# A change to a kernel

A Trainium2 kernel in Tile for eight cores. Each change is traced through the code before it is run; then its result is given, and at the end why.

## The inputs

From the reference program:

~~~python
kernel_name = 'mk_recurrent_d1_jaxref_r8_1856e0'
~~~

The reference program's inputs, by name, type and shape, before any split over the cores:

~~~text
L0_attn_x: bfloat16 [2, 1024, 512]
L0_attn_w_qkv: bfloat16 [1536, 512]
L0_attn_b_qkv: bfloat16 [1536]
L0_attn_w_out: bfloat16 [512, 512]
L0_attn_b_out: bfloat16 [512]
L0_ffn_w_gate: bfloat16 [8, 170, 64]
L0_ffn_w_up: bfloat16 [8, 170, 64]
L0_ffn_w_down: bfloat16 [8, 64, 170]
~~~

## The kernel

This version passes the check below.

~~~python
import numpy as np
import ml_dtypes
import concourse.bass as bass
import concourse.tile as tile
from concourse import mybir
from concourse.masks import make_identity
BF = mybir.dt.bfloat16
F32 = mybir.dt.float32
AF = mybir.ActivationFunctionType
ALU = mybir.AluOpType
AX = mybir.AxisListType
def input_shard_spec():
    return {"L0_attn_x": ("core_a", None, None)}
def _oct_struct():
    triples = [(1, 2, 3), (1, 4, 5), (1, 7, 6), (2, 4, 6), (2, 5, 7), (3, 4, 7), (3, 6, 5)]
    s = np.zeros((8, 8, 8), np.int64)
    s[0, 0, 0] = 1
    for i in range(1, 8):
        s[0, i, i] = 1
        s[i, 0, i] = 1
        s[i, i, 0] = -1
    for a, b, c in triples:
        for x, y, z in ((a, b, c), (b, c, a), (c, a, b)):
            s[x, y, z] = 1
            s[y, x, z] = -1
    return s
OCT = _oct_struct()
def _sign(i, k):
    return int(OCT[i ^ k, i, k])
def _tables():
    bf = ml_dtypes.bfloat16
    pos = np.arange(1024, dtype=np.float64)
    kal = np.zeros((4, 5, 4, 2, 1024), np.float32)
    qal = np.zeros((4, 5, 4, 2, 1024), np.float32)
    for r in range(4):
        for g in range(2):
            for j in range(4):
                v = (2.0 ** (-(8 * r + 2 * j + g + 1) / 4.0)) * pos
                a1 = v.astype(bf).astype(np.float64)
                a2 = (v - a1).astype(bf).astype(np.float64)
                a3 = (v - a1 - a2).astype(bf).astype(np.float64)
                kal[r, 0, j, g] = 1.0
                kal[r, 1, j, g] = a1
                kal[r, 2, j, g] = a2
                kal[r, 3, j, g] = a3
                kal[r, 4, j, g] = 1.0
                qal[r, 1:4, j, g] = 1.0
                qal[r, 4, j, g] = -v
    signs = np.zeros((128, 4), np.float32)
    for v, (s0, s1) in enumerate(((1, 1), (1, -1), (-1, 1), (-1, -1))):
        signs[:64, v] = s0
        signs[64:, v] = s1
    mk = np.zeros((128, 2, 128), np.float32)
    for p in range(128):
        mk[p, 0, p + 1 :] = -1e30
        mk[p, 1, :p] = -1e30
    return kal.astype(bf), qal.astype(bf), signs, mk.astype(bf)
VAR = {(1, 1): 0, (1, -1): 1, (-1, 1): 2, (-1, -1): 3}
def kernel(tc, ins, outs):
    nc = tc.nc
    x = ins["L0_attn_x"]
    wqkv = ins["L0_attn_w_qkv"]
    bqkv = ins["L0_attn_b_qkv"]
    wout = ins["L0_attn_w_out"]
    bout = ins["L0_attn_b_out"]
    wg, wu, wd = ins["L0_ffn_w_gate"], ins["L0_ffn_w_up"], ins["L0_ffn_w_down"]
    out = outs[0]
    kal_np, qal_np, signs_np, mk_np = _tables()
    t_kal = nc.inline_tensor(kal_np, name="t_kal")
    t_qal = nc.inline_tensor(qal_np, name="t_qal")
    t_signs = nc.inline_tensor(signs_np, name="t_signs")
    t_mk = nc.inline_tensor(mk_np, name="t_mk")
    groups = [list(range(8))]
    with (
        tc.sbuf_pool(name="const", bufs=1) as cp,
        tc.sbuf_pool(name="work", bufs=2) as wp,
        tc.sbuf_pool(name="pexp", bufs=6) as pp,
        tc.psum_pool(name="ps_s", bufs=5) as ps_s,
        tc.psum_pool(name="ps_o", bufs=1) as ps_o,
        tc.psum_pool(name="ps_m", bufs=2) as ps_m,
    ):
        pid = nc.sync.partition_id()
        r4 = pid % 4
        gpid = nc.gpsimd.partition_id()
        gr4 = gpid % 4
        tb4 = nc.tensor.partition_id() // 4 * 4
        xt = cp.tile([128, 8, 512], BF, name="xt")
        xv = x[0].rearrange("(t p) d -> p t d", p=128)
        nc.sync.dma_start(out=xt[:, 0:2], in_=xv[:, 0:2])
        nc.scalar.dma_start(out=xt[:, 2:4], in_=xv[:, 2:4])
        nc.sync.dma_start(out=xt[:, 4:6], in_=xv[:, 4:6])
        nc.scalar.dma_start(out=xt[:, 6:8], in_=xv[:, 6:8])
        wq3 = cp.tile([128, 3, 512], BF, name="wq3")
        nc.sync.dma_start(
            out=wq3[:], in_=wqkv.rearrange("(k r) c -> r k c", k=3)[bass.ds(r4 * 128, 128)]
        )
        b3 = cp.tile([128, 3, 1], BF, name="b3")
        nc.sync.dma_start(
            out=b3[:], in_=bqkv.rearrange("(k r o) -> r k o", k=3, o=1)[bass.ds(r4 * 128, 128)]
        )
        mk = cp.tile([128, 2, 128], BF, name="mk")
        nc.sync.dma_start(out=mk[:], in_=t_mk[:])
        ident = cp.tile([128, 128], BF, name="ident")
        eps = cp.tile([128, 1], F32, name="eps")
        nc.gpsimd.memset(eps[:], 1e-5)
        warm = cp.tile([128, 1], F32, name="warm")
        nc.scalar.activation(warm[:], eps[:], AF.Sqrt)
        make_identity(nc, ident[:])
        kaug = cp.tile([128, 2, 1024], BF, name="kaug")
        nc.gpsimd.memset(kaug[:].rearrange("p g q -> p (g q)").bitcast(F32), 0.0)
        qp = cp.tile([128, 2, 4, 1024], BF, name="qp")
        nc.gpsimd.memset(qp[:].rearrange("p g j q -> p (g j q)").bitcast(F32), 0.0)
        nc.gpsimd.dma_start(
            out=kaug[0:20], in_=t_kal[bass.ds(gr4, 1)].rearrange("o r j g q -> (o r j) g q")
        )
        for j in range(4):
            nc.gpsimd.dma_start(
                out=qp[j : 17 + j : 4, :, j],
                in_=t_qal[bass.ds(gr4, 1)].rearrange("o r j g q -> (o r) j g q")[:, j],
            )
        wgu = cp.tile([85, 2, 2, 8, 64], BF, name="wgu")
        for m, w in enumerate((wg, wu)):
            for h in range(2):
                nc.sync.dma_start(out=wgu[:, m, h], in_=w.rearrange("j (h p) d -> h p j d", h=2)[h])
        wdn = cp.tile([128, 4, 170], BF, name="wdn")
        nc.sync.dma_start(out=wdn[:], in_=wd.rearrange("(t j) d o -> (j d) t o", j=2))
        signs = cp.tile([128, 4], F32, name="signs")
        nc.sync.dma_start(out=signs[:], in_=t_signs[:])
        ones_f = cp.tile([128, 128], F32, name="ones_f")
        nc.gpsimd.memset(ones_f[:], 1.0)
        ones_r = cp.tile([128, 128], BF, name="ones_r")
        nc.gpsimd.memset(ones_r[:], 0.0)
        nc.gpsimd.memset(ones_r[0:1, :], 1.0)
        mt = cp.tile([128, 8, 2, 128], BF, name="mt")
        nc.gpsimd.memset(mt[:].rearrange("p t g c -> p (t g c)").bitcast(F32), 0.0)
        vv = cp.tile([128, 8, 8, 18], BF, name="vv")
        nc.gpsimd.memset(vv[:, :, :, 16:18], 1.0)
        zeros = cp.tile([128, 128], BF, name="zeros")
        nc.gpsimd.memset(zeros[:], 0.0)
        bias = cp.tile([128, 4], F32, name="bias")
        def st_tile(shape, dt):
            return ps_s.tile(shape, dt, name="st", tag="s")
        def s_tile(shape, dt):
            return ps_s.tile(shape, dt, name="s", tag="s")
        def m_tile(shape, dt):
            return ps_m.tile(shape, dt, name="m", tag="m")
        rr = [0]
        def h_tile(shape, dt):
            rr[0] ^= 1
            return (s_tile if rr[0] else st_tile)(shape, dt)
        mv = cp.tile([128, 8, 2], F32, name="mv")
        rstd = cp.tile([128, 8], F32, name="rstd")
        nmr = cp.tile([128, 8], F32, name="nmr")
        xn = cp.tile([128, 8, 512], BF, name="xn")
        xnT = cp.tile([128, 4, 1024], BF, name="xnT")
        xoT = cp.tile([128, 4, 4, 256], BF, name="xoT")
        def ln_stats(ts):
            for t in ts:
                st6 = wp.tile([128, 6], F32, name="st6", tag="st6", bufs=4)
                nc.vector.bn_stats(out=st6[:], in_=xt[:, t])
                nc.vector.bn_aggr(out=mv[:, t], in_=st6[:])
            a, b = ts[0], ts[-1] + 1
            sd = wp.tile([128, b - a], F32, name="sd", tag="sd")
            nc.scalar.activation(sd[:], mv[:, a:b, 1], AF.Sqrt, bias=eps[:])
            return sd
        def ln_norm(ts, sd):
            a, b = ts[0], ts[-1] + 1
            nc.vector.reciprocal(rstd[:, a:b], sd[:])
            nc.vector.scalar_tensor_tensor(
                out=nmr[:, a:b], in0=mv[:, a:b, 0], scalar=-1.0, in1=rstd[:, a:b], op0=ALU.mult, op1=ALU.mult
            )
            for t in ts:
                nc.vector.tensor_scalar(
                    xn[:, t], xt[:, t], rstd[:, t : t + 1], nmr[:, t : t + 1], op0=ALU.mult, op1=ALU.add
                )
        def xT(t):
            ps = s_tile([128, 2, 4, 128], BF)
            for u in range(2):
                for c in range(4):
                    nc.tensor.transpose(ps[:, u, c], xn[:, t + u, 128 * c : 128 * c + 128], ident[:])
            return ps
        wqkT = cp.tile([128, 2, 4, 128], BF, name="wqkT")
        wvT = cp.tile([128, 4, 128], BF, name="wvT")
        def weight_turns():
            perm = ident[:].rearrange("p (j g d) -> p g d j", j=4, g=2)
            for kind in (1, 0):
                ps = h_tile([128, 4, 128], F32)
                for c in range(4):
                    nc.tensor.matmul(
                        ps[:, c].rearrange("p (g d j) -> p g d j", g=2, j=4), wq3[:, kind, 128 * c : 128 * c + 128], perm,
                        start=True, stop=True,
                    )
                nc.scalar.copy(wqkT[:, kind], ps[:])
            permc = cp.tile([128, 128], BF, name="permc")
            nc.vector.tensor_copy(permc[:].rearrange("p (g d j) -> p g d j", g=2, j=4), perm)
            ps = h_tile([128, 2], F32)
            nc.tensor.matmul(ps[:], permc[:], b3[:, 0:2].rearrange("p k o -> p (k o)"), start=True, stop=True)
            nc.scalar.copy(bias[:, 0:2], ps[:])
            nc.scalar.mul(bias[:, 3:4], ps[:, 0:1], 0.25)
            nc.gpsimd.tensor_copy(bias[:, 2:3], b3[:, 2])
            ps = h_tile([128, 4, 128], BF)
            for c in range(4):
                nc.tensor.transpose(ps[:, c], wq3[:, 2, 128 * c : 128 * c + 128], ident[:])
            nc.scalar.copy(wvT[:], ps[:])
        qd = cp.tile([128, 2, 1024], BF, name="qd")
        def proj_k(hf):
            cs = slice(512 * hf, 512 * hf + 512)
            ps = h_tile([128, 512], F32)
            for c in range(4):
                nc.tensor.matmul(ps[:], wqkT[:, 1, c], xnT[:, c, cs], start=(c == 0), stop=(c == 3))
            for g in range(2):
                gs = slice(64 * g, 64 * g + 64)
                nc.scalar.activation(kaug[64:128, g, cs], ps[gs], AF.Identity, bias=bias[gs, 1:2])
        def proj_q(hf):
            cs = slice(512 * hf, 512 * hf + 512)
            ps = h_tile([128, 512], F32)
            for c in range(4):
                nc.tensor.matmul(ps[:], wqkT[:, 0, c], xnT[:, c, cs], start=(c == 0), stop=(c == 3))
            for g in range(2):
                gs = slice(64 * g, 64 * g + 64)
                if hf == 1 and g == 0:
                    nc.scalar.activation(qd[64:128, g, cs], ps[gs], AF.Identity, bias=bias[gs, 3:4], scale=0.25)
                else:
                    nc.vector.tensor_scalar(
                        qd[64:128, g, cs], ps[gs], bias[gs, 0:1], 0.25, op0=ALU.add, op1=ALU.mult
                    )
            for j in range(4):
                eng = (nc.sync, nc.gpsimd)[j % 2]
                eng.dma_start(out=qp[64 + j : 128 : 4, :, j, cs], in_=qd[64 + j : 128 : 4, :, cs])
        def proj_v(hf):
            ps = h_tile([128, 4, 128], F32)
            for u in range(4):
                t = 4 * hf + u
                for c in range(4):
                    nc.tensor.matmul(
                        ps[:, u], xnT[:, c, 128 * t : 128 * t + 128], wvT[:, c], start=(c == 0), stop=(c == 3)
                    )
            nc.scalar.copy(
                vv[:, 4 * hf : 4 * hf + 4, :, 0:16], ps[:].rearrange("p u (h d) -> p u h d", h=8)
            )
        def turn(t, eng):
            ps = xT(t)
            eng(xnT[:, :, 128 * t : 128 * t + 256].rearrange("p c (u q) -> p u c q", u=2), ps[:])
        def own_dma(hf):
            nc.sync.dma_start(
                out=xoT[:, :, 0, 128 * hf : 128 * hf + 128], in_=xnT[:, :, bass.ds(512 * hf + r4 * 128, 128)]
            )
        sums = cp.tile([128, 3], F32, name="sums")
        nc.gpsimd.memset(sums[:], 0.0)
        junk = cp.tile([128, 1024], BF, name="junk")
        mean = cp.tile([128, 3], F32, name="mean")
        thr = cp.tile([128, 3], F32, name="thr")
        nthr = cp.tile([128, 3], F32, name="nthr")
        prod = cp.tile([128, 2], F32, name="prod")
        zhalf = prod[:, 1:2]
        tgu = cp.tile([85, 2, 2, 512], BF, name="tgu")
        wgu_f = wgu[:].rearrange("p m h j d -> p m h (j d)")
        tdn = cp.tile([128, 4, 170], BF, name="tdn")
        tT = cp.tile([128, 4, 2, 2, 170], BF, name="tT")
        aD = cp.tile([85, 2, 4, 512], BF, name="aD")
        woT = cp.tile([128, 4, 512], BF, name="woT")
        def ternary(dst, src, m, np_):
            tmp = wp.tile(list(src.shape), BF, name="tern", tag="tern")
            nc.vector.tensor_scalar(tmp[:], src, nthr[0:np_, m : m + 1], None, op0=ALU.is_lt)
            nc.vector.scalar_tensor_tensor(
                out=dst, in0=src, scalar=thr[0:np_, m : m + 1], in1=tmp[:], op0=ALU.is_gt, op1=ALU.subtract
            )
        def absum(m):
            if m < 2:
                nc.scalar.activation(
                    junk[0:85], wgu[:, m].rearrange("p h j d -> p (h j d)"), AF.Abs, accum_out=sums[0:85, m : m + 1]
                )
                return
            nc.scalar.activation(
                junk[:, 0:680], wdn[:].rearrange("p t o -> p (t o)"), AF.Abs, accum_out=sums[:, 2:3]
            )
        def scales():
            ps = m_tile([128, 3], F32)
            nc.tensor.matmul(ps[:], ones_f[:], sums[:], start=True, stop=True)
            nc.vector.tensor_scalar(mean[:], ps[:], 1.0 / 87040.0, None, op0=ALU.mult)
            nc.vector.tensor_scalar(thr[:], mean[:], 0.5, None, op0=ALU.mult)
            nc.vector.tensor_scalar(nthr[:], mean[:], -0.5, None, op0=ALU.mult)
            nc.vector.tensor_mul(prod[:, 0:1], mean[:, 0:1], mean[:, 1:2])
            nc.vector.scalar_tensor_tensor(
                out=prod[:, 1:2], in0=prod[:, 0:1], scalar=0.25, in1=mean[:, 2:3], op0=ALU.mult, op1=ALU.mult
            )
        def variants(tt):
            ts = slice(128 * tt, 128 * tt + 128)
            for v in range(1, 4):
                nc.gpsimd.tensor_scalar(
                    xoT[:, :, v, ts], xoT[:, :, 0, ts], signs[:, v : v + 1], 1.0, op0=ALU.mult, op1=ALU.mult
                )
        def prep_gu(m):
            ps = m_tile([128, 4, 2, 86], BF)
            for jp in range(4):
                for h in range(2):
                    nc.tensor.transpose(
                        ps[:, jp, h, 0:85], tgu[:, m, h, 128 * jp : 128 * jp + 128], ident[0:85, 0:85]
                    )
            nc.scalar.copy(tT[:, :, 0, m].rearrange("p j (h o) -> p j h o", h=2), ps[:, :, :, 0:85])
            nc.sync.dma_start(out=tT[0:64, :, 1, m], in_=tT[64:128, :, 0, m])
            nc.gpsimd.dma_start(out=tT[64:128, :, 1, m], in_=tT[0:64, :, 0, m])
        def prep_wo(c2):
            ps = m_tile([128, 2, 4, 128], BF)
            for u in range(2):
                c = 2 * c2 + u
                for t in range(4):
                    nc.tensor.transpose(ps[:, u, t], wo[:, t, 128 * c : 128 * c + 128], ident[:])
            nc.scalar.copy(woT[:, 2 * c2 : 2 * c2 + 2], ps[:].rearrange("p u t c -> p u (t c)"))
        def prep_dn():
            ps = m_tile([85, 2, 4, 128], BF)
            for h in range(2):
                for t in range(4):
                    nc.tensor.transpose(ps[:, h, t], tdn[:, t, 85 * h : 85 * h + 85], ident[:])
            psf = ps[:].rearrange("p h t c -> p h (t c)")
            nc.vector.tensor_copy(aD[:, :, 0], psf)
            nc.scalar.mul(aD[:, :, 1], psf, -1.0)
            nc.gpsimd.tensor_copy(aD[:, :, 2:4], aD[:, :, 0:2])
        engs = {mybir.EngineType.PE, mybir.EngineType.Activation, mybir.EngineType.DVE}
        manual = tc.manual_schedule(engines=engs)
        manual.__enter__()
        sd0 = ln_stats([0, 1])
        sd1 = ln_stats([2, 3])
        ln_norm([0, 1], sd0)
        ln_norm([2, 3], sd1)
        weight_turns()
        turn(0, nc.scalar.copy)
        sd2 = ln_stats([4, 5])
        turn(2, nc.vector.tensor_copy)
        absum(0)
        absum(1)
        sd3 = ln_stats([6, 7])
        ln_norm([4, 5], sd2)
        ln_norm([6, 7], sd3)
        own_dma(0)
        variants(0)
        wo = cp.tile([128, 4, 512], BF, name="wo")
        nc.sync.dma_start(out=wo[:], in_=wout.rearrange("(t p) c -> p t c", p=128))
        xo = cp.tile([128, 2, 512], BF, name="xo")
        for h in range(2):
            nc.sync.dma_start(out=xo[:, h], in_=x[0, bass.ds(512 * h + r4 * 128, 128), :])
        bo = cp.tile([128, 512], BF, name="bo")
        nc.gpsimd.memset(bo[:].bitcast(F32), 0.0)
        nc.sync.dma_start(out=bo[0:1, :], in_=bout.rearrange("(o c) -> o c", o=1))
        proj_k(0)
        proj_q(0)
        absum(2)
        turn(4, nc.vector.tensor_copy)
        proj_v(0)
        scales()
        turn(6, nc.scalar.copy)
        ternary(tgu[:, 0], wgu_f[:, 0], 0, 85)
        proj_k(1)
        ternary(tgu[:, 1], wgu_f[:, 1], 1, 85)
        proj_q(1)
        prep_gu(0)
        own_dma(1)
        variants(1)
        nc.scalar.activation(warm[:], rstd[:, 7:8], AF.Exp)
        gout = cp.tile([128, 2, 512], F32, name="gout")
        hbs = [cp.tile([128, 8, 170], BF, name=f"hb{t}") for t in range(2)]
        hTs = [cp.tile([85, 16, 128], BF, name=f"hT{t}") for t in range(2)]
        def gate(tt, k):
            ps = m_tile([128, 2, 170], F32)
            for c in range(4):
                J = (2 * c) ^ k
                v = VAR[(_sign(2 * c, k), _sign(2 * c + 1, k))]
                nc.tensor.matmul(
                    ps[:], xoT[:, c, v, 128 * tt : 128 * tt + 128], tT[:, J // 2, J % 2],
                    start=(c == 0), stop=(c == 3),
                )
            th = wp.tile([128, 170], F32, name="th", tag="th")
            nc.scalar.activation(th[:], ps[:, 0], AF.Tanh, scale=thr[:, 0:1])
            gu = wp.tile([128, 2, 170], F32, name="gu", tag="gu")
            nc.scalar.copy(gu[:], ps[:])
            pr = wp.tile([128, 170], F32, name="pr", tag="pr")
            nc.gpsimd.tensor_mul(pr[:], gu[:, 0], gu[:, 1])
            pt_ = wp.tile([128, 170], F32, name="pt_", tag="pt_")
            nc.gpsimd.tensor_mul(pt_[:], pr[:], th[:])
            nc.gpsimd.tensor_add(hbs[tt][:, k], pt_[:], pr[:])
        def hturn(tt, q):
            ps = m_tile([85, 8, 128], BF)
            for u in range(8):
                nc.tensor.transpose(
                    ps[:, u], hbs[tt][:].rearrange("p k (h o) -> p (k h) o", h=2)[:, 8 * q + u], ident[:]
                )
            nc.vector.tensor_copy(hTs[tt][:, 8 * q : 8 * q + 8], ps[:])
        def down(tt, kk):
            ps = m_tile([128, 128], F32)
            n = 0
            for i in range(8):
                k0, k1 = 2 * kk, 2 * kk + 1
                j0, j1 = i ^ k0, i ^ k1
                b0 = j0 + (0 if _sign(i, k0) > 0 else 8)
                b1 = j1 + (0 if _sign(i, k1) > 0 else 8)
                while b1 < b0:
                    b1 += 16
                for h in range(2):
                    rhs = aD[:, h].rearrange("p s c -> p (s c)")
                    step = b1 - b0
                    rhs = rhs.rearrange("p (b d) -> p b d", d=64)[:, b0 : b1 + 1 : step]
                    nc.tensor.matmul(
                        ps[:].rearrange("p (a d) -> p a d", a=2), hTs[tt][:, 2 * i + h], rhs,
                        start=(n == 0), stop=(n == 15),
                    )
                    n += 1
            tz = wp.tile([128, 128], F32, name="tz", tag="tz")
            nc.scalar.activation(tz[:], ps[:], AF.Tanh, scale=zhalf)
            zc = wp.tile([128, 128], F32, name="zc", tag="zc")
            nc.scalar.mul(zc[:], ps[:], zhalf)
            nc.gpsimd.tensor_mul(tz[:], tz[:], zc[:])
            nc.gpsimd.tensor_add(gout[:, tt, 128 * kk : 128 * kk + 128], tz[:], zc[:])
        def ffn_pieces():
            P = [(gate, 0, k) for k in range(6)] + [(hturn, 0, 0)] + [(gate, 0, 6), (gate, 0, 7)]
            P += [(gate, 1, 0), (prep_dn,), (hturn, 0, 1), (gate, 1, 1), (prep_wo, 0), (gate, 1, 2), (prep_wo, 1)]
            P += [(gate, 1, 3), (gate, 1, 4), (gate, 1, 5), (gate, 1, 6), (hturn, 1, 0), (gate, 1, 7), None]
            P += [(hturn, 1, 1)] + [(down, t, kk) for t in (1, 0) for kk in range(4)]
            return P
        osend = [cp.tile([128, 8, 128], BF, name=f"osend{h}") for h in range(2)]
        orecv = [cp.tile([128, 8, 128], BF, name=f"orecv{h}") for h in range(2)]
        def s_banks(c):
            if c == 0:
                return [[(0, 0, 128, 0), (1, 0, 256, 128)]]
            if c == 1:
                return [[(0, 0, 384, 0)], [(1, 0, 512, 0)]]
            if c == 2:
                return [[(0, 0, 512, 0)], [(1, 0, 512, 0)], [(0, 512, 128, 0), (1, 512, 256, 128)]]
            return [[(0, 0, 512, 0)], [(1, 0, 512, 0)], [(0, 512, 384, 0)], [(1, 512, 512, 0)]]
        pms = {}
        def s_bank(c, g, segs, j):
            ps = s_tile([128, 512], F32)
            for i, (u, lo, n, off) in enumerate(segs):
                q0 = 128 * (2 * c + u)
                nc.tensor.matmul(
                    ps[:, off : off + n], qp[:, g, j, q0 : q0 + 128], kaug[:, g, lo : lo + n], start=(i == 0),
                    stop=True, skip_group_check=True,
                )
            for u, lo, n, off in segs:
                d = 128 * (2 * c + u) - lo
                if d < n:
                    nc.tensor.matmul(
                        ps[:, off + d : off + d + 128], ident[:], mk[:, 0], start=False, stop=True,
                        skip_group_check=True,
                    )
            for u, lo, n, off in segs:
                if c < 2:
                    nc.vector.tensor_reduce(
                        out=mt[:, 2 * c + u, g, j : j + 1], in_=ps[:, off : off + n], axis=AX.X, op=ALU.max,
                        negate=True,
                    )
                    continue
                if (c, g) not in pms:
                    pms[c, g] = wp.tile([128, 2, 4, 2], F32, name="pm", tag="pm")
                nc.vector.tensor_reduce(
                    out=pms[c, g][:, u, j, lo // 512 : lo // 512 + 1], in_=ps[:, off : off + n], axis=AX.X, op=ALU.max
                )
        def max_combine(c, g):
            if c >= 2:
                nc.vector.tensor_reduce(
                    out=mt[:, 2 * c : 2 * c + 2, g, 0:4],
                    in_=pms[c, g][:], axis=AX.X, op=ALU.max, negate=True,
                )
        def max_post(c, g, eng2=nc.sync):
            ps = m_tile([128, 2, 128], BF)
            for u in range(2):
                nc.tensor.transpose(ps[:, u], mt[:, 2 * c + u, g], ident[:])
            mr = wp.tile([4, 256], BF, name="mr", tag="mr")
            nc.vector.tensor_copy(mr[:], ps[0:4].rearrange("p u q -> p (u q)"))
            for j in range(4):
                eng = nc.sync if j % 2 == 0 else eng2
                eng.dma_start(out=qp[j : j + 1, g, j, 256 * c : 256 * c + 256], in_=mr[j : j + 1])
        def st_unit(c, g, j, kp):
            ps = st_tile([128, 512], F32)
            for kk in range(2):
                kb = 2 * kp + kk
                q0 = 256 * c + (128 if (kp == c and kk == 1) else 0)
                n = 256 * (c + 1) - q0
                nc.tensor.matmul(
                    ps[:, 256 * kk : 256 * kk + n], kaug[:, g, 128 * kb : 128 * kb + 128],
                    qp[:, g, j, q0 : q0 + n], start=(kk == 0), stop=(kp < c), skip_group_check=True,
                )
            return ps
        def st_exp(c, g, j, kp, ps):
            w = 512 if kp < c else 384
            if kp == c:
                for kk in range(2):
                    nc.tensor.matmul(
                        ps[:, 256 * kk : 256 * kk + 128], ident[:], mk[:, 1], start=False, stop=True,
                        skip_group_check=True,
                    )
            pt = pp.tile([128, 512], BF, name="pt", tag="pt")
            nc.scalar.activation(pt[:, 0:w], ps[:, 0:w], AF.Exp)
            return pt
        def pv(c, g, j, kp, pt, ops):
            for kk in range(2):
                kb = 2 * kp + kk
                for u in range(1 if (kp == c and kk == 1) else 0, 2):
                    col = 256 * kk + (0 if (kp == c and kk == 1) else 128 * u)
                    nc.tensor.matmul(
                        ops[:, u, 2 * j + g, 0:17], pt[:, col : col + 128], vv[:, kb, 2 * j + g, 0:17],
                        start=False, stop=False, skip_group_check=True,
                    )
        def norm_chunk(c, ops):
            rc = wp.tile([128, 2, 8, 1], F32, name="rc", tag="rc")
            nc.vector.reciprocal(rc[:], ops[:, :, :, 16:17])
            on = wp.tile([128, 2, 8, 16], BF, name="on", tag="on")
            nc.vector.tensor_mul(on[:], ops[:, :, :, 0:16], rc[:].to_broadcast([128, 2, 8, 16]))
            return on
        def send_chunk(c, on):
            h, s = c // 2, 2 * (c % 2)
            ps = m_tile([128, 2, 128], BF)
            for u in range(2):
                nc.tensor.transpose(ps[:, u], on[:, u].rearrange("p h d -> p (h d)"), ident[:])
            nc.vector.tensor_scalar(osend[h][:, s : s + 2], ps[:], bias[:, 2:3], None, op0=ALU.add)
            nc.scalar.activation(osend[h][:, s + 4 : s + 6], ps[:], AF.Identity, bias=bias[:, 2:3])
        def exchange_half(h):
            with tc.collective(replica_groups=groups, shared_outs=[orecv[h][:]], sems=1) as cc:
                (recv,) = cc.sems
                inc = cc.remote_dma_broadcast_einops(
                    orecv[h][:], osend[h][:], remote_sem=recv, rearrange="R p S f -> S p R f"
                )
                cc.wait_inc(recv, inc, acquire=[orecv[h][:]])
        def finish_half(h, parts):
            n = 512 // parts
            yos = [cp.tile([128, n], BF, name=f"yown{h}{i}") for i in range(parts)]
            yas = [cp.tile([128, 8, n], BF, name=f"yall{h}{i}") for i in range(parts)]
            with tc.collective(replica_groups=groups, shared_outs=[t[:] for t in yas], sems=parts) as cc:
                incs = []
                for i in range(parts):
                    cs = slice(n * i, n * i + n)
                    ps = m_tile([128, n], F32)
                    nc.tensor.matmul(ps[:], ones_r[:], bo[:, cs], start=True, stop=False)
                    for R in range(4):
                        nc.tensor.matmul(
                            ps[:], orecv[h][:, bass.ds(tb4 + R, 1)].rearrange("p o f -> p (o f)"), woT[:, R, cs],
                            start=False, stop=(R == 3),
                        )
                    sg = wp.tile([128, n], F32, name="sg", tag="sg")
                    nc.vector.tensor_mul(sg[:], ps[:], gout[:, h, cs])
                    nc.vector.tensor_add(yos[i][:], sg[:], xo[:, h, cs])
                    incs.append(
                        cc.remote_dma_broadcast_einops(
                            yas[i][:], yos[i][:], remote_sem=cc.sems[i], repeat="R p f -> S p R f"
                        )
                    )
                for i in range(parts):
                    cc.wait_inc(cc.sems[i], incs[i], acquire=[yas[i][:]])
            for i in range(parts):
                cs = slice(n * i, n * i + n)
                for b in range(2):
                    eng = nc.sync if b == 0 or h == 1 else nc.scalar
                    eng.dma_start(
                        out=out[b, 512 * h : 512 * h + 512, cs].rearrange("(r p) d -> p r d", p=128),
                        in_=yas[i][:, 4 * b : 4 * b + 4],
                    )
        def fill_gen():
            for p in ffn_pieces():
                if p is not None:
                    p[0](*p[1:])
                yield
        order = (0, 2, 3, 1)
        steps = [(c, g) for c in order for g in range(2)]
        units = [(c, g, j, kp) for c, g in steps for kp in range(c + 1) for j in range(4)]
        sbanks = [(c, g, i, j) for c, g in steps for i in range(len(s_banks(c))) for j in range(4)]
        fill = fill_gen()
        opss = {}
        posts, sends, pend = [], [], []
        state = {"s": 0}
        def do_s():
            if state["s"] == len(sbanks):
                return
            c, g, i, j = sbanks[state["s"]]
            state["s"] += 1
            s_bank(c, g, s_banks(c)[i], j)
            if i == len(s_banks(c)) - 1 and j == 3:
                max_combine(c, g)
                posts.append((c, g))
        def do_pv(c, g, j, kp, pt):
            if c not in opss:
                opss[c] = ps_o.tile([128, 2, 8, 17], F32, name="ops", tag="ops")
                nc.tensor.matmul(
                    opss[c][:].rearrange("p a b d -> p (a b d)"), zeros[:], bo[:, 0:272], start=True, stop=False,
                    skip_group_check=True,
                )
            pv(c, g, j, kp, pt, opss[c])
            if (g, j, kp) == (1, 3, c):
                sends.append((c, norm_chunk(c, opss[c])))
        def do_send():
            c, on = sends.pop(0)
            send_chunk(c, on)
            if c == 3:
                exchange_half(1)
            if c == 1:
                exchange_half(0)
        for _ in range(4):
            do_s()
        prep_gu(1)
        max_post(*posts.pop(0), nc.gpsimd)
        proj_v(1)
        for _ in range(4):
            do_s()
        max_post(*posts.pop(0), nc.gpsimd)
        for i in range(4):
            do_s()
            if i % 2:
                next(fill)
        S_MARKS = ((0, 12), (8, 28), (40, 64), (56, 72), (68, 80))
        F_MARKS = ((0, 2), (10, 11), (63, 28), (75, 32))
        def ramp(marks, i):
            for (a, x), (b, y) in zip(marks, marks[1:]):
                if i <= b:
                    return x + -(-(y - x) * (i - a) // (b - a))
            return marks[-1][1]
        filled = 2
        LAG = 2
        for i, (c, g, j, kp) in enumerate(units):
            pt = st_exp(c, g, j, kp, st_unit(c, g, j, kp))
            ready, posts = posts, []
            todo = len(sends)
            pend.append((c, g, j, kp, pt))
            want_s = ramp(S_MARKS, i + 1)
            want_f = ramp(F_MARKS, i + 1)
            while True:
                more = False
                if state["s"] < min(want_s, len(sbanks)):
                    do_s()
                    more = True
                if filled < min(want_f, 32):
                    next(fill, None)
                    filled += 1
                    more = True
                if not more:
                    break
            if len(pend) > LAG:
                do_pv(*pend.pop(0))
            if i == 6:
                ternary(tdn[:], wdn[:], 2, 128)
            for p in ready:
                max_post(*p)
            for _ in range(todo):
                do_send()
            if i == len(units) - 6:
                finish_half(1, 1)
        while pend:
            do_pv(*pend.pop(0))
        while sends:
            do_send()
        finish_half(0, 2)
        manual.__exit__(None, None, None)
~~~

## The check

Each version is built for the chip and then run in the instruction-level simulator with its race detector on. The run must end, and the outputs must be finite and agree with the reference within bounds. A version can fail by a data race, a semaphore race, a deadlock, NaN or inf, wrong values, a read of memory that it has not written, or a refusal by the build. The simulator fills memory that was never written with NaN and refuses most reads of bytes that still belong to an earlier tile. Tile gives a tile its slot at its first write; tiles of one tag take their slots in the order in which the code first writes them, while other ready work may be reordered; a deadlock over slots is found when the kernel is built. The race detector takes semaphore waits and drains, with what follows from them, as order. Queue order serves between TensorE's matmuls and transposes, except in the row-tile case below; on another engine it does not order a compute instruction's write after an earlier compute instruction's read, whatever the distance. It also counts as data races, when nothing orders them, two engines on one PSUM bank and 32-partition quadrant, reads included; two matmuls from different row tiles of one tiling mode into one bank and quadrant; and two Pool instructions in which different Q7 cores both read or both write the same 16 partitions, the cores being counted from each operand's start partition. A wait on an engine's compute instruction covers its earlier compute instructions. Most reads of SBUF or PSUM bytes last written under another tensor's name are refused, padding included.

## Change 1, to the kernel above

~~~diff
--- before.py
+++ after.py
@@ -50,10 +50,9 @@
     for v, (s0, s1) in enumerate(((1, 1), (1, -1), (-1, 1), (-1, -1))):
         signs[:64, v] = s0
         signs[64:, v] = s1
-    mk = np.zeros((128, 2, 128), np.float32)
+    mk = np.zeros((128, 512), np.float32)
     for p in range(128):
-        mk[p, 0, p + 1 :] = -1e30
-        mk[p, 1, :p] = -1e30
+        mk[p, 385 + p :] = -1e30
     return kal.astype(bf), qal.astype(bf), signs, mk.astype(bf)
 VAR = {(1, 1): 0, (1, -1): 1, (-1, 1): 2, (-1, -1): 3}
 def kernel(tc, ins, outs):
@@ -74,7 +73,7 @@
     with (
         tc.sbuf_pool(name="const", bufs=1) as cp,
         tc.sbuf_pool(name="work", bufs=2) as wp,
-        tc.sbuf_pool(name="pexp", bufs=6) as pp,
+        tc.sbuf_pool(name="pexp", bufs=8) as pp,
         tc.psum_pool(name="ps_s", bufs=5) as ps_s,
         tc.psum_pool(name="ps_o", bufs=1) as ps_o,
         tc.psum_pool(name="ps_m", bufs=2) as ps_m,
@@ -98,7 +97,7 @@
         nc.sync.dma_start(
             out=b3[:], in_=bqkv.rearrange("(k r o) -> r k o", k=3, o=1)[bass.ds(r4 * 128, 128)]
         )
-        mk = cp.tile([128, 2, 128], BF, name="mk")
+        mk = cp.tile([128, 512], BF, name="mk")
         nc.sync.dma_start(out=mk[:], in_=t_mk[:])
         ident = cp.tile([128, 128], BF, name="ident")
         eps = cp.tile([128, 1], F32, name="eps")
@@ -436,30 +435,30 @@
                     stop=True, skip_group_check=True,
                 )
             for u, lo, n, off in segs:
-                d = 128 * (2 * c + u) - lo
-                if d < n:
-                    nc.tensor.matmul(
-                        ps[:, off + d : off + d + 128], ident[:], mk[:, 0], start=False, stop=True,
-                        skip_group_check=True,
-                    )
-            for u, lo, n, off in segs:
                 if c < 2:
-                    nc.vector.tensor_reduce(
-                        out=mt[:, 2 * c + u, g, j : j + 1], in_=ps[:, off : off + n], axis=AX.X, op=ALU.max,
-                        negate=True,
-                    )
-                    continue
-                if (c, g) not in pms:
-                    pms[c, g] = wp.tile([128, 2, 4, 2], F32, name="pm", tag="pm")
-                nc.vector.tensor_reduce(
-                    out=pms[c, g][:, u, j, lo // 512 : lo // 512 + 1], in_=ps[:, off : off + n], axis=AX.X, op=ALU.max
-                )
+                    if (c, g) not in pms:
+                        pms[c, g] = wp.tile([128, 2, 4], F32, name="pm1", tag="pm1")
+                    dst = pms[c, g][:, u, j : j + 1]
+                else:
+                    if (c, g) not in pms:
+                        pms[c, g] = wp.tile([128, 2, 4, 2], F32, name="pm", tag="pm")
+                    dst = pms[c, g][:, u, j, lo // 512 : lo // 512 + 1]
+                if lo + n == 128 * (2 * c + u) + 128:
+                    mj = wp.tile([128, 512], BF, name="mj", tag="mj")
+                    nc.vector.tensor_tensor_reduce(
+                        out=mj[:, 0:n], in0=ps[:, off : off + n], in1=mk[:, 512 - n : 512], scale=1.0, scalar=-3e38,
+                        op0=ALU.add, op1=ALU.max, accum_out=dst,
+                    )
+                else:
+                    nc.vector.tensor_reduce(out=dst, in_=ps[:, off : off + n], axis=AX.X, op=ALU.max)
         def max_combine(c, g):
             if c >= 2:
                 nc.vector.tensor_reduce(
                     out=mt[:, 2 * c : 2 * c + 2, g, 0:4],
                     in_=pms[c, g][:], axis=AX.X, op=ALU.max, negate=True,
                 )
+            else:
+                nc.vector.tensor_scalar(mt[:, 2 * c : 2 * c + 2, g, 0:4], pms[c, g][:], -1.0, None, op0=ALU.mult)
         def max_post(c, g, eng2=nc.sync):
             ps = m_tile([128, 2, 128], BF)
             for u in range(2):
@@ -477,19 +476,19 @@
                 n = 256 * (c + 1) - q0
                 nc.tensor.matmul(
                     ps[:, 256 * kk : 256 * kk + n], kaug[:, g, 128 * kb : 128 * kb + 128],
-                    qp[:, g, j, q0 : q0 + n], start=(kk == 0), stop=(kp < c), skip_group_check=True,
+                    qp[:, g, j, q0 : q0 + n], start=(kk == 0), stop=True, skip_group_check=True,
                 )
             return ps
         def st_exp(c, g, j, kp, ps):
             w = 512 if kp < c else 384
-            if kp == c:
-                for kk in range(2):
-                    nc.tensor.matmul(
-                        ps[:, 256 * kk : 256 * kk + 128], ident[:], mk[:, 1], start=False, stop=True,
-                        skip_group_check=True,
-                    )
             pt = pp.tile([128, 512], BF, name="pt", tag="pt")
             nc.scalar.activation(pt[:, 0:w], ps[:, 0:w], AF.Exp)
+            if kp == c:
+                diag = pt[:].rearrange("p (a b) -> p a b", a=2)[:, :, 0:128]
+                nc.gpsimd.affine_select(
+                    out=diag, in_=diag, pattern=[[0, 2], [1, 128]], compare_op=ALU.is_ge, fill=0.0, base=0,
+                    channel_multiplier=-1,
+                )
             return pt
         def pv(c, g, j, kp, pt, ops):
             for kk in range(2):
~~~

### Trace

1. The diff, in order.
 - `_tables`: `mk` becomes [128, 512], with -1e30 from column 385+p; the key-major half disappears.
 - `pexp` bufs goes from 6 to 8.
 - The `mk` tile becomes [128, 512] bf16.
 - `s_bank`: the masking matmul into the "s" banks is removed. A `tensor_tensor_reduce` on VectorE reads PSUM and `mk`, writes `mj` (new tag) and accumulates into `pm1` (new tag) or `pm`.
 - `max_combine`: for c < 2, a negating `tensor_scalar` writes `mt`.
 - `st_unit`: `stop` is always True.
 - `st_exp`: the mask matmul before the Exp is removed; a GpSimd `affine_select` edits `pt` after it.

2. Mask table against its slices. `in1=mk[:, 512 - n : 512]` puts slice index i at column 512-n+i. Masked columns begin at 385+p, so i >= n-127+p is masked. The segment ends at the diagonal tile's end, so its last 128 indices are that tile, and key offset p is i = n-128+p, which is kept. For n=128, p=0: column 384 is kept and 385 is masked. For n=512, p=127: masking would begin at column 512, so nothing is masked. The table is right. The inline tensor and the tile are both [128, 512], and the load writes all of it under the name `mk`.

3. Does the condition `lo + n == 128 * (2 * c + u) + 128` select the same segments as the removed `d < n`?
 - c=0: 0+128=128 and 0+256=256, both diagonal.
 - c=1: 384 and 512, both diagonal.
 - c=2: 512 against 640 and against 768 is not; 512+128=640 and 512+256=768 are.
 - c=3: the first two are not; 512+384=896 and 512+512=1024 are.
 The selection matches.

4. Are all cells of the maxima written before being combined? For c < 2, `dst = pms[c, g][:, u, j : j + 1]` runs over u 0..1 and j 0..3, filling eight cells of [128, 2, 4]. For c >= 2, `lo // 512` takes 0 and 1 for each u, filling sixteen. `do_s` calls `max_combine` after the last bank and j == 3. The new `tensor_scalar` has [128, 2, 4] on both sides and multiplies by -1. No unwritten cell is read.

5. Operands of the new VectorE instruction: `in0` is fp32 PSUM, `in1` is SBUF bf16, `out` is SBUF bf16, and the accumulator output is fp32. The Trainium skill's PSUM page allows a VectorE instruction at most one tensor input from PSUM, and here there is one. -1e30 plus a score stays finite in bf16, and the seed -3e38 lies inside fp32 range. `mj` is never read; its two slots are rewritten by VectorE alone, with Tile tracking each release. `pm1` follows the order (0,0), (0,1), (1,0), (1,1), each combined right after its last bank, so its two slots suffice.

6. PSUM groups. In the "s" bank the first score matmul has start=True, and the reductions follow as tracked readers. In `st_unit`, kk=0 clears the bank's bits, and kk=1 writes columns 256 onward, which are clear and hence overwritten. For kp == c the writes cover 0:256 and 256:384; `w` is 384. Removing the mask leaves no unwritten column read. Each "s" tag tile occupies one bank, so ACT and TensorE are separated by Tile's tracking.

7. The `affine_select` geometry. Partition p is the key offset and the last pattern index q is the query offset. The value is q - p; `is_ge` keeps q >= p, which is causal. The view `[:, :, 0:128]` with a=2 covers columns 0:128 and 256:384, the two diagonal blocks. Its output reaches `pv` under the same tile, so the PE waits on it. Start partition 0 keeps each Q7 core on its own 16 partitions. Space grows by 2 KiB for `pexp`, 0.5 KiB for `mk`, 2 KiB for `mj`, and little for `pm1`; this is small.

8. Could GpSimd close a cycle? An `affine_select` waits only on its Exp, which waits on the PE's score matmuls and a slot among eight. `LAG = 2` consumes `pt` tiles soon after. The collective in `exchange_half(1)` needs only c=3 results, complete before the c=1 selects it might delay. `finish_half(1, 1)` needs PE work issued before the remaining units. No cycle appears.

9. What does the Exp now see above the diagonal? Before, `mk[:, 1]` added -1e30 there. Now the raw score minus the causal row maximum goes in. The ALiBi rows give `kal` rows 1..3 summing to +slope·k and `qal` row 4 equal to -slope·q, so a key ahead of the query gains slope·(k-q) > 0. The head with r=0, j=0, g=0 has slope 2**(-1/4) = 0.841. In the diagonal block k-q reaches 127, so the term reaches 106.8.

10. Does the row maximum cancel it? `mt` holds the maximum over k <= q only, where the positional term is at most 0; it sits near the content scores. The argument is therefore about 106.8 plus a content difference. fp32 and bf16 overflow near exp(88.7). Key p=127 against query 0 exceeds it by about 18. The content difference would have to be below -18 at every such pair to avoid this, and with layer-normed activations and the 0.25 scale that is not plausible. Head r=0, g=1 has slope 0.707, giving 89.8, on the edge too. Hence Exp writes +inf into `pt` on the cores with `pid % 4` equal to 0, in every diagonal block. The Trainium skill's ScalarE page gives Exp range handling but no clamp that would hold it finite.

11. Is the infinity erased before it matters? `affine_select` fills 0.0 at p > q, and the overflowing positions are among those. With a true select, PV then receives finite values and the final result is right. If the selection is formed by multiplication, inf times 0 is NaN. The Trainium skill does not say how the select is formed. In either case an instruction has written inf on the way, and the removed matmul was what prevented it.

12. Weighing. Masks, segments, slots, groups and queue dependencies close. The open fault is certain numerically: inf in `pt` from the steepest head's first diagonal unit. Whether it counts depends on the run objecting to inf in an intermediate. The likelier forecast is a failure by inf on the way; a pass remains possible through the zero fill.

Verdict before the run: it produces NaN or inf (chance of passing: 36 in 100).

### Result

The version produced NaN or inf.

~~~text
concourse.bass_interp.WorkerFailure: Worker process crashed during simulation: 1 (exit code 1), 2 (exit code 1), 3 (exit code 1), 4 (exit code 1), 5 (exit code 1)
Worker 1 raised bass_rust.NonfiniteError: dt.float32@st_561_set:[[512, 128], [1, 384]]_acted has 341 nonfinite elements, 0.6937662760416667%
(The other workers' errors are in this exception's `raised`, and on stderr.)
~~~

## Trying a fix

Steps 9 and 10 found it: the 384-wide `st_561_set` is a `kp == c` unit, and 341 of its Exp results are nonfinite. The scores need an upper bound before Exp. Clamping on VectorE keeps the mask matmul off TensorE and leaves selection to `affine_select`.

~~~diff
--- before.py
+++ after.py
@@ -482,4 +482,6 @@
         def st_exp(c, g, j, kp, ps):
             w = 512 if kp < c else 384
+            if kp == c:
+                nc.vector.tensor_scalar(ps[:, 0:w], ps[:, 0:w], 30.0, None, op0=ALU.min)
             pt = pp.tile([128, 512], BF, name="pt", tag="pt")
             nc.scalar.activation(pt[:, 0:w], ps[:, 0:w], AF.Exp)
~~~

Causal scores minus their row maximum lie near or below zero, so a ceiling of 30 leaves them alone; keys ahead yield at most exp(30), finite, and `affine_select` zeroes them. The clamp writes fp32 PSUM in place over the 384 written columns, between tracked matmul and Exp, with no new tile. It depends only on earlier work, so no cycle is expected. Remaining risk lies in the later, not yet reached select and exchange. Chance of passing: 85 in 100.

The patched version passed the check.

The run confirms that a ceiling of 30 before the Exp ends the nonfinite results, and that the select, fed finite values, leaves outputs within bounds; the patched version was not run on a chip. The patch cures the fault and keeps the change whole. It gives up the direct step from matmul to Exp: a VectorE pass over PSUM now lies between. `ps[:, 0:w]` also covers columns 128:256, where `ps[:, 0:128]` and `ps[:, 256:384]` would do.

## Why change 1 failed

The deciding rule comes from the message: a nonfinite result of an activation is refused where it is written, so a fill that comes later cannot excuse it. Before the change, the matmul with `mk[:, 1]` put -1e30 on every key ahead of its query, and the Exp gave 0 there.

On a chip only the checker objects: the select is meant to replace those entries with 0.0 before `pv` reads them (not run).

The trace in hindsight. The forecast was right. Steps 9 and 10 decided it, and step 11 saw that inf is written on the way however the select is formed. Step 8 is false in "needs only c=3 results": `h = c // 2` makes `osend[1]` hold c=2 and c=3; the order (0, 2, 3, 1) still completes both first. Step 10's "on the cores with `pid % 4` equal to 0" and its judgement on content scores rest on the slopes and on content scores that were not computed. Its "in every diagonal block" does not follow for the flatter heads: for r=0, j=3, g=0 the slope is 0.297 and 127 positions give only 37.8. Its "no clamp" overlooks that the Trainium skill's ScalarE page names a clamp of out-of-range inputs; in the simulator Exp was nonfinite all the same. The message names workers 1 to 5, and only two of the eight cores have `pid % 4` equal to 0, so the fault is likely not confined to those two; for the workers not named the core set stays open. Step 12's doubt, whether inf in an intermediate counts, is settled: it does. How the select treats inf was not settled, since in the patched version it receives finite values.

To carry over. When a causal mask moves from before an Exp to after it, compute the largest unmasked argument, positional bias included, against a maximum taken only over the allowed keys.
